# Image network of linear attention, gating with a scan, and two involutions

A Trainium2 kernel in Tile, and a series of changes to it. Each change is traced through the code, then its result is given.

The kernel sends each image through phases that hand results on through DRAM tiles such as `x1_d`, `x3_d`, `c3_d` and `strips`. Apart from the scan, the phases are software pipelines over turns: loads are issued one or two turns ahead and stores collected in one turn are issued in the next; in all of these but the last, small statistics run as generator chains moved on by `step()`. In the first involution phase `LAG` sets how many turns each stage trails the first, and `taken(name)` hands out loaded tiles in the order of loading. The tensor engine does products, transposes and part of the sums in PSUM, the vector and scalar engines evacuate and normalise, and `nc.sync` moves data. The framework derives waits from the written order of accesses to tiles, and a tag's slots limit how many of its tiles are live at once.

## The inputs

The reference program's inputs, by name, type and shape:

~~~text
x: float32 [16, 64, 64, 256]
L0_conv_Wqkv: float32 [256, 768]
L0_conv_Wout: float32 [256, 256]
L0_conv_bout: float32 [256]
L0_conv_ln_scale: float32 [256]
L0_conv_ln_bias: float32 [256]
L1_conv_ca_w1: float32 [16, 256]
L1_conv_ca_w2: float32 [256, 16]
L1_conv_lsa_w: float32 [7, 7, 2, 1]
L1_conv_A: float32 [1, 16]
L1_conv_d_w: float32 [1, 1]
L1_conv_d_b: float32 [1]
L1_conv_B_w: float32 [16, 1]
L1_conv_B_b: float32 [16]
L1_conv_C_w: float32 [16, 1]
L1_conv_C_b: float32 [16]
L1_conv_bn_gamma: float32 [256]
L1_conv_bn_beta: float32 [256]
L2_conv_Wr: float32 [256, 64]
L2_conv_br: float32 [64]
L2_conv_gamma: float32 [64]
L2_conv_beta: float32 [64]
L2_conv_mean: float32 [64]
L2_conv_var: float32 [64]
L2_conv_Ws: float32 [64, 144]
L2_conv_bs: float32 [144]
L2_conv_Wi: float32 [256, 256]
L2_conv_bi: float32 [256]
L3_conv_w_reduce: float32 [256, 64]
L3_conv_gamma: float32 [64]
L3_conv_beta: float32 [64]
L3_conv_mean: float32 [64]
L3_conv_var: float32 [64]
L3_conv_w_span: float32 [64, 784]
L3_conv_b_span: float32 [784]
~~~

## The kernel

This version passes the check below. Parts that the changes do not touch are left out, as marked.

~~~python
from contextlib import ExitStack
import numpy as np
import concourse.bass as bass
import concourse.tile as tile
from concourse import mybir
from concourse._compat import with_exitstack
F32 = mybir.dt.float32
AF = mybir.ActivationFunctionType
ALU = mybir.AluOpType
AX = mybir.AxisListType
PSUM = bass.MemoryType.PSUM
P = 128
C = 256
HW = 64
NT = HW * HW
NCH = 8
CT = 512
NB = 32
GN_EPS = 1e-5
LN_EPS = 1e-6
BN1_EPS = 1e-5
BN_EPS = 1e-3
PW = HW + 2
PR = HW // 2 + 2
TR, TC = 3, 8
NTR, NTC = 22, HW // TC
TILE_IN = (TR + 6) * (TC + 6)
TILE_OUT = TR * TC
SPAN = P + (TR - 1) * (TC + 6) + TC - 1
def involution_segments():
    cuts = sorted({-(-tap * C // 9) for tap in range(10)} | set(range(0, C + 1, 16)))
    return [(9 * o // C, 9 * o % C, o, n - o) for o, n in zip(cuts, cuts[1:])]
@with_exitstack
def network(ctx: ExitStack, tc: tile.TileContext, a: dict, out: bass.AP):
    nc = tc.nc
    NI = a["x"].shape[0]
    cp = ctx.enter_context(tc.tile_pool(name="const", bufs=1))
    small = ctx.enter_context(tc.tile_pool(name="small", bufs=3))
    dram = ctx.enter_context(tc.tile_pool(name="dram", bufs=1, space=bass.MemoryType.DRAM))
    def const(name, shape, src=None):
        t = cp.tile(shape, F32, tag=name, name=name)
        if src is not None:
            nc.sync.dma_start(out=t, in_=src)
        return t
    gates = ExitStack()
    gp = gates.enter_context(tc.tile_pool(name="gates", bufs=1))
    def gconst(name, shape):
        return gp.tile(shape, F32, tag=name, name=name)
# ... lines 49 to 62 left out
    x1_d = dram.tile([NI, 2, P, NT], F32, tag="x1_d", name="x1_d")
    x_d = dram.tile([NI, NCH, P, 2, CT], F32, tag="x_d", name="x_d")
    fac_d = dram.tile([NI * NB, P], F32, tag="fac_d", name="fac_d")
    x2_d = dram.tile([NI, NCH, P, 2, CT], F32, tag="x2_d", name="x2_d")
    x3_d = dram.tile([NI, NT, C], F32, tag="x3_d", name="x3_d")
    c3_d = dram.tile([NI, P, 2, NT], F32, tag="c3_d", name="c3_d")
    strips = dram.tile([NI, 2, HW + 9, TC + 6, NTC, P], F32, tag="strips", name="strips")
    def inv_sqrt(dst, var, eps):
        n = dst.shape[-1]
        v = small.tile([P, n], F32, tag=f"isq{n}", name="isq")
        nc.vector.tensor_scalar(v, var, eps, None, ALU.add)
        nc.gpsimd.tensor_tensor(dst, v, mhalf[:, :n], ALU.pow)
    chains = []
    def step():
        for c in list(chains):
            if next(c, c) is c:
                chains.remove(c)
    def group_norm(stats, pool):
        mv = small.tile([P, 2, 2], F32, tag="gn_mv", name="gn_mv")
# ... lines 82 to 84 left out
        pg = pool.tile([P, CT], F32, tag="sm", name="pg")
        nc.tensor.matmul(pg[:, 0:2], lhsT=gmat, rhs=mv[:, :, 0], start=True, stop=True)
        gm = small.tile([P, 2], F32, tag="gn_m", name="gn_m")
        nc.vector.tensor_copy(gm, pg[:, 0:2])
        dev = small.tile([P, 2], F32, tag="gn_d", name="gn_d")
# ... lines 90 to 93 left out
        pv = pool.tile([P, CT], F32, tag="sm", name="pv")
        nc.tensor.matmul(pv[:, 0:2], lhsT=gmat, rhs=dev, start=True, stop=True)
        rstd = small.tile([P, 2], F32, tag="gn_r", name="gn_r")
# ... lines 97 to 99 left out
    def normalised(dst, src, gm, rstd, nb):
        nc.scalar.activation(dst[:, 0], src[:, 0], AF.Identity, bias=nb[:, 0:1], scale=rstd[:, 0:1])
        nc.vector.tensor_scalar(
            dst[:, 1], src[:, 1], gm[:, 1:2], rstd[:, 1:2], ALU.subtract, ALU.mult
        )
# ... lines 105 to 111 left out
    with ExitStack() as st:
        pc = st.enter_context(tc.tile_pool(name="a_const", bufs=1))
        def aconst(name, shape, src=None):
            t = pc.tile(shape, F32, tag=name, name=name)
            if src is not None:
                nc.sync.dma_start(out=t, in_=src)
            return t
# ... lines 119 to 121 left out
        for v in (wo[:, 0], wo[:, 1], bout):
            mean = small.tile([P, 1], F32, tag="wmean", name="wmean")
# ... lines 124 to 132 left out
        slots = st.enter_context(tc.tile_pool(name="a_slots", bufs=8))
        wk = st.enter_context(tc.tile_pool(name="a_work", bufs=2))
        tr = st.enter_context(tc.tile_pool(name="a_tr", bufs=3, space=PSUM))
        mm = st.enter_context(tc.tile_pool(name="a_mm", bufs=2, space=PSUM))
        sm = st.enter_context(tc.tile_pool(name="a_sm", bufs=1, space=PSUM))
        st0, gn0, qkv, ctx_m, om, st1, mxs = {}, {}, {}, {}, {}, {}, {}
        loaded, stores = {}, []
        def load(kind, i, ch):
            if kind == "xin":
                t = []
                for k in range(2):
                    t.append(wk.tile([P, 2, C], F32, tag="xin", name="xin", bufs=4))
                    t0 = ch * CT + k * 256
                    nc.sync.dma_start(
                        out=t[k], in_=a["x"][i, t0 : t0 + 256, :].rearrange("(d p) c -> p d c", p=P)
                    )
            else:
                tag = "xn" if kind == "xn" else "x1"
                t = wk.tile([P, 2, CT], F32, tag=tag, name=kind, bufs=2 if kind == "xn" else 4)
                src = x_d[i, ch]
                if kind == "xm":
                    src = x1_d[i, :, :, ch * CT : (ch + 1) * CT].rearrange("h p t -> p h t")
                nc.sync.dma_start(out=t, in_=src)
            loaded[kind, i, ch] = t
        def entered(i, ch):
            if ch == 0:
# ... lines 159 to 169 left out
                st0[i] = wk.tile([P, 2, NCH, 6], F32, tag="st0", name="st0")
            xin = loaded.pop(("xin", i, ch))
            xc = wk.tile([P, 2, CT], F32, tag="x1", name="xc", bufs=4)
            for h in range(2):
                pt = tr.tile([P, CT], F32, tag="tr", name="pt")
# ... lines 175 to 183 left out
        def norm0(i):
            _, gm, rstd = yield from group_norm(st0.pop(i), sm)
            nb = small.tile([P, 2], F32, tag="gn_b", name="gn_b")
# ... lines 187 to 189 left out
        normal = {}
        def normalised0(i, hf, ch):
            xn = loaded.pop(("xn", i, ch))
            normalised(xn, xn, *gn0[i])
            normal[i, hf, ch] = xn
        def attended(i, hf, ch, between):
            if ch == 0:
                qa = slots.tile([P, 32, NB, 4], F32, tag="slot", name="qa")
                ka = slots.tile([P, 32, NB, 4], F32, tag="slot", name="ka")
                va = slots.tile([P, 32, 129], F32, tag="slot", name="va")
# ... lines 200 to 203 left out
            for dp in range(2):
                pq = mm.tile([P, 2, CT], F32, tag="mm", name="pq")
# ... lines 206 to 229 left out
        def tree_max(parts, halves):
            t = wk.tile([P, 1024], F32, tag="y", name="mx", bufs=3)
# ... lines 232 to 238 left out
        def context(i, hf):
# ... lines 240 to 247 left out
            pk = sm.tile([P, CT], F32, tag="sm", name="pk")
            nc.tensor.transpose(pk[:, 0:P], t[:, 0:P], ident)
            kmc = small.tile([P, 1], F32, tag="kmc", name="kmc")
            nc.vector.tensor_reduce(kmc, pk[:, 0:P], AX.X, ALU.max)
            diag = wk.tile([P, P], F32, tag="diag", name="diag")
            nc.vector.tensor_scalar(diag, ident, kmc, None, ALU.mult)
            yield
            pb = sm.tile([P, CT], F32, tag="sm", name="pb")
# ... lines 256 to 264 left out
            pctx = sm.tile([P, CT], F32, tag="sm", name="pctx")
# ... lines 266 to 270 left out
            rz = small.tile([P, 1], F32, tag="rz", name="rz")
            nc.vector.reciprocal(rz, pctx[:, 128:129])
            cs = wk.tile([P, 132], F32, tag="cs", name="cs")
# ... lines 274 to 276 left out
        def weighted(i, hf):
# ... lines 278 to 302 left out
            om[i, hf] = slots.tile([P, NB, 32, 4], F32, tag="slot", name="o")
        def output(i, hf, jg):
            qa = qkv[i, hf][0]
            pt = tr.tile([P, CT], F32, tag="tr", name="pt")
# ... lines 307 to 310 left out
            qT = wk.tile([P, CT], F32, tag="t", name="qT", bufs=4)
# ... lines 312 to 314 left out
            po = mm.tile([P, 2, CT], F32, tag="mm", name="po")
# ... lines 316 to 321 left out
            rq = small.tile([P, 2, 2, 4], F32, tag="rq", name="rq")
# ... lines 323 to 330 left out
        def projected0(i, ch):
            if ch == 0:
                st1[i] = wk.tile([P, 2, NCH, 6], F32, tag="st1", name="st1")
                mxs[i] = wk.tile([P, 2, NCH], F32, tag="mxs", name="mxs")
            x1 = loaded.pop(("x1", i, ch))
            oT = []
            for hf in range(2):
                pt = tr.tile([P, CT], F32, tag="tr", name="pt")
# ... lines 339 to 344 left out
                t = wk.tile([P, CT], F32, tag="t", name="oT", bufs=4)
# ... lines 346 to 348 left out
            py = mm.tile([P, 4, C], F32, tag="mm", name="py")
# ... lines 350 to 355 left out
            y = wk.tile([P, 4, C], F32, tag="y", name="y", bufs=3)
            nc.vector.tensor_tensor(y, py, bout.unsqueeze(1).broadcast_to([P, 4, C]), ALU.add)
            ss = small.tile([P, 4], F32, tag="ss", name="ss")
            sq = wk.tile([P, C], F32, tag="sq", name="sq", bufs=1)
# ... lines 360 to 362 left out
            rsy = small.tile([P, 4], F32, tag="rsy", name="rsy")
# ... lines 364 to 367 left out
            for h in range(2):
                pt = tr.tile([P, CT], F32, tag="tr", name="pt")
# ... lines 370 to 373 left out
                t = wk.tile([P, CT], F32, tag="t", name="yT", bufs=4)
# ... lines 375 to 387 left out
        def gate1(i):
            mv, gm, rstd = yield from group_norm(st1.pop(i), sm)
            av = small.tile([P, 2, 2], F32, tag="av", name="av")
            nc.vector.tensor_copy(av[:, :, 0], mv[:, :, 0])
            nc.vector.tensor_reduce(av[:, :, 1], mxs.pop(i), AX.X, ALU.max)
            for h in range(2):
                nc.vector.tensor_scalar(
# ... lines 395 to 398 left out
            ph = sm.tile([P, CT], F32, tag="sm", name="ph")
# ... lines 400 to 403 left out
            hr = small.tile([16, 2], F32, tag="hr", name="hr")
            nc.vector.tensor_scalar(hr, ph[0:16, 0:2], 0.0, None, ALU.max)
            hs = small.tile([16, 1], F32, tag="hs", name="hs")
            nc.vector.tensor_tensor(hs, hr[:, 0:1], hr[:, 1:2], ALU.add)
            yield
            pg = sm.tile([P, CT], F32, tag="sm", name="pgate")
# ... lines 410 to 413 left out
            gate = small.tile([P, 2], F32, tag="gate", name="gate")
# ... lines 415 to 419 left out
        def mapped(i, ch):
            xc = loaded.pop(("xm", i, ch))
            affine(xc, xc, i)
            px = mm.tile([P, 4, C], F32, tag="mm", name="px")
# ... lines 424 to 431 left out
        def jobs(n):
            m, t = divmod(n, NCH)
            i, hf = divmod(m, 2)
            def at(k):
                return 0 <= k < NI
            todo = []
            if at(i):
                todo.append(("q", i, hf, t))
            if hf == 0:
                if at(i + 1):
                    todo.append(("xin", i + 1, t))
            elif at(i - 1):
                todo.append(("x1", i - 1, t))
            if at(i - 2) and (t >= 2 if hf == 0 else t < 2):
                todo.append(("xm", i - 2, (t - 2) % NCH))
            return todo
        PARTS = ((), (), (0,), (1,), (2,), (3,), (4, 5), (6, 7))
        def loads(n):
            for job in jobs(n):
                if job[0] == "q":
                    load("xn", job[1], job[3])
                else:
                    load(*job)
        for ch in range(NCH):
            load("xin", 0, ch)
            entered(0, ch)
            for dst, src in stores:
                nc.sync.dma_start(out=dst, in_=src)
            stores.clear()
        while chains:
            step()
        loads(0)
        normalised0(0, 0, 0)
        projecting = None
        for n in range(2 * NCH * (NI + 1) + NCH + 2):
            m, t = divmod(n, NCH)
            before = divmod(m - 1, 2)
            done, stores[:] = list(stores), []
            for dst, src in done:
                nc.sync.dma_start(out=dst, in_=src)
            loads(n + 1)
            if t == 0 and 0 <= before[0] < NI:
                chains.append(context(*before))
            if t == 1 and 0 <= before[0] < NI:
                chains.append(weighted(*before))
            todo = {job[0]: job[1:] for job in jobs(n)}
            parts = [output(*before, jg) for jg in PARTS[t]] if 0 <= before[0] < NI else []
            step()
            if projecting:
                next(projecting, None)
            projecting = None
            for p in parts[:1]:
                next(p)
            if "x1" in todo:
                projecting = projected0(*todo["x1"])
                next(projecting)
            def between(dp):
                step()
                if dp == 0:
                    for p in parts:
                        if p is not parts[0]:
                            next(p)
                    for p in parts:
                        next(p, None)
                    if projecting:
                        next(projecting)
            if "q" in todo:
                attended(*todo["q"], between)
            else:
                for dp in range(2):
                    between(dp)
            for job in jobs(n + 1):
                if job[0] == "q":
                    normalised0(*job[1:])
            if "xin" in todo:
                entered(*todo["xin"])
            step()
            if "xm" in todo:
                mapped(*todo["xm"])
            step()
            if t == NCH - 1 and 0 <= before[0] < NI:
                del qkv[before], ctx_m[before]
                if m >= 3 and m % 2:
                    for k in range(2):
                        om.pop((m // 2 - 1, k), None)
    with ExitStack() as st:
        pc = st.enter_context(tc.tile_pool(name="s_const", bufs=1))
        wk = st.enter_context(tc.tile_pool(name="s_work", bufs=3))
        tr = st.enter_context(tc.tile_pool(name="s_tr", bufs=2, space=PSUM))
        mm = st.enter_context(tc.tile_pool(name="s_mm", bufs=2, space=PSUM))
        sm = st.enter_context(tc.tile_pool(name="s_sm", bufs=2, space=PSUM))
        def sconst(name, shape, src=None):
            t = pc.tile(shape, F32, tag=name, name=name)
            if src is not None:
                nc.sync.dma_start(out=t, in_=src)
            return t
# ... lines 528 to 535 left out
        with tc.tile_pool(name="s_conv", bufs=1) as pcv:
            bmask = pcv.tile([P, 7, HW], F32, tag="bmask", name="bmask")
            nc.sync.dma_start(out=bmask, in_=a["bmask"])
            lsa = pcv.tile([P, 7, 7, 2], F32, tag="lsa", name="lsa")
# ... lines 540 to 542 left out
            band = pcv.tile([P, 7, 2, HW], F32, tag="band", name="band")
            term = pcv.tile([P, 7, 2, HW], F32, tag="term", name="term")
# ... lines 545 to 566 left out
        psc = sm.tile([P, NI, NB], F32, tag="sm", name="psc")
# ... lines 568 to 592 left out
        for ch in range(NCH):
            for b in range(0, NI, 8):
                n = min(8, NI - b)
                pr = tr.tile([P, CT], F32, tag="tr", name="pr")
# ... lines 597 to 601 left out
                rows = wk.tile([40, CT], F32, tag="rows", name="rows")
                nc.scalar.copy(rows[0 : 5 * n], pr[0 : 5 * n, :])
                pa = tr.tile([P, CT], F32, tag="tr", name="pa")
                pbc = mm.tile([P, 2, CT], F32, tag="mm", name="pbc")
# ... lines 606 to 609 left out
                da = wk.tile([P, CT], F32, tag="da", name="da")
                nc.scalar.activation(da, pa, AF.Exp)
                hst = wk.tile([P, CT], F32, tag=f"hst{b}", name="hst", bufs=2)
# ... lines 613 to 618 left out
                hc = wk.tile([P, CT], F32, tag="hc", name="hc")
                nc.vector.tensor_tensor(hc, hst, pbc[:, 1, :], ALU.mult)
                pys = tr.tile([P, CT], F32, tag="tr", name="pys")
# ... lines 622 to 633 left out
        for k in range(0, NI * NB, P):
            n = min(P, NI * NB - k)
            pt = tr.tile([P, CT], F32, tag="tr", name="pt")
# ... lines 637 to 639 left out
            fr = wk.tile([P, P], F32, tag="fr", name="fr")
# ... lines 641 to 643 left out
        for i in range(NI):
            st2 = wk.tile([P, 2, NCH, 6], F32, tag="st2", name="st2")
            for ch in range(NCH):
                tk = slice(ch * CT, (ch + 1) * CT)
                x1 = wk.tile([P, 2, CT], F32, tag="x1", name="x1", bufs=4)
                nc.sync.dma_start(out=x1, in_=x1_d[i, :, :, tk].rearrange("h p t -> p h t"))
                pf = wk.tile([P, CT], F32, tag="pf", name="pf", bufs=4)
# ... lines 651 to 683 left out
    def folded(pool, name, mean, var, gamma, beta, shift):
        v = pool.tile([P, 5], F32, tag=f"{name}_v", name="v")
# ... lines 686 to 691 left out
        sb = pool.tile([P, 3], F32, tag=f"{name}_sb", name="sb")
# ... lines 693 to 700 left out
    def scaled(pool, psum, w, rstd, gm, n, tag):
        t = pool.tile([P, 2, n], F32, tag=tag, name=tag)
        for h in range(2):
            nc.vector.tensor_scalar(t[:, h], w[:, h], rstd[:, h : h + 1], None, ALU.mult)
        pm = psum.tile([P, CT], F32, tag="sm", name="pm")
# ... lines 706 to 713 left out
    with ExitStack() as st:
        pc = st.enter_context(tc.tile_pool(name="b_const", bufs=1))
        wk = st.enter_context(tc.tile_pool(name="b_work", bufs=2))
        xs_p = st.enter_context(tc.tile_pool(name="b_xs", bufs=6))
        pd_p = st.enter_context(tc.tile_pool(name="b_pd", bufs=2))
        tr = st.enter_context(tc.tile_pool(name="b_tr", bufs=2, space=PSUM))
        sm = st.enter_context(tc.tile_pool(name="b_sm", bufs=1, space=PSUM))
        pwp = st.enter_context(tc.tile_pool(name="b_pw", bufs=3, space=PSUM))
        acc = st.enter_context(tc.tile_pool(name="b_acc", bufs=2, space=PSUM))
        gmb = {}
        def bconst(name, shape, src=None):
            t = pc.tile(shape, F32, tag=name, name=name)
            if src is not None:
                nc.sync.dma_start(out=t, in_=src)
            return t
# ... lines 729 to 746 left out
        def load(name, shape, *parts, bufs=2):
            t = wk.tile(shape, F32, tag=name, name=name, bufs=bufs)
            for dst, src in parts:
                nc.sync.dma_start(out=dst(t), in_=src)
            loaded.append((name, t))
        def taken(name):
            n = [k for k, _ in loaded].index(name)
            return loaded.pop(n)[1]
        def load_layer1(i, rc):
            tks = [slice(g * 2048 + rc * 256, g * 2048 + rc * 256 + 256) for g in range(2)]
            load("x1", [P, 2, 2, 256], *(
                (lambda t, g=g: t[:, :, g], x1_d[i, :, :, tks[g]].rearrange("h p t -> p h t"))
                for g in range(2)
            ))
            load("pf", [P, 2, 256], *(
                (lambda t, g=g: t[:, g], facr[i, tks[g]].partition_broadcast(P)) for g in range(2)
            ))
        def load_centred(i, rc):
            x3n = x3_d[i].rearrange("(g r w) c -> g w r c", g=2, w=HW)
            load("xc", [P, 4, C], *(
                (lambda t, g=g: t[g * HW : (g + 1) * HW], x3n[g][:, rc * 4 : rc * 4 + 4])
                for g in range(2)
            ))
        def end_of_layer1(i, rc):
            if rc == 0:
                st0[i] = wk.tile([P, 2, NCH, 6], F32, tag="st0", name="st0")
            x1, pf = taken("x1"), taken("pf")
            zs = [wk.tile([P, 2, 256], F32, tag="z", name="z", bufs=1), pf]
            for h, z in enumerate(zs):
                nc.vector.scalar_tensor_tensor(
                    z, x1[:, h], gm1[:, i, h : h + 1], pf, ALU.subtract, ALU.mult
                )
            yield
            x2 = wk.tile([P, 2, CT], F32, tag="x2", name="x2")
            for h, z in enumerate(zs):
                nc.scalar.activation(
                    z, z, AF.Relu, bias=bnp[:, 1, h : h + 1], scale=ab[:, 0, i, h : h + 1]
                )
                nc.gpsimd.tensor_tensor(
                    x2[:, h].rearrange("p (t g) -> p g t", g=2), z, x1[:, h], ALU.add
                )
            stores.append((x2_d[i, rc], x2))
            yield
            for h in range(2):
                nc.vector.bn_stats(st0[i][:, h, rc, :], x2[:, h])
            if rc == NCH - 1:
                chains.append(norm2(i))
        def norm2(i):
            _, gm, rstd = yield from group_norm(st0.pop(i), sm)
            wrs = wk.tile([P, 2, 64], F32, tag="wrs", name="wrs")
            w = wk.tile([P, 2, C], F32, tag="wis", name="wis")
# ... lines 798 to 801 left out
            pm = sm.tile([P, CT], F32, tag="sm", name="pm")
# ... lines 803 to 809 left out
            b2 = small.tile([64, 1], F32, tag="b2", name="b2")
            nc.vector.tensor_scalar(b2, pm[0:64, 2:3], sb2[0:64, 2:3], sb2[0:64, 1:2], ALU.mult, ALU.add)
            bis = small.tile([P, 2], F32, tag="bis", name="bis")
            nc.vector.tensor_tensor(bis, bi, pm[:, 0:2], ALU.subtract)
            gn2[i] = (wrs, b2, w, bis)
        def projected(i, rc):
            _, _, w, bis = gn2[i]
            x2 = taken("x2p")
            for fh in range(2):
                px = tr.tile([P, CT], F32, tag="tr", name="px")
                for h in range(2):
                    nc.tensor.matmul(
                        px, lhsT=w[:, h, fh * P : (fh + 1) * P], rhs=x2[:, h],
                        start=(h == 0), stop=(h == 1),
                    )
                nc.scalar.activation(
                    lines[:, fh, rc * 4 + 1 : rc * 4 + 5, 2 : 2 * HW + 2],
                    px.rearrange("p (r t) -> p r t", t=P),
                    AF.Identity, bias=bis[:, fh : fh + 1],
                )
            if rc == NCH - 1:
                cols = pad[:, :, :, 1 : HW + 1, :]
                nc.scalar.copy(cols[:, :, 0:1, :, 1], cols[:, :, 32:33, :, 0])
                nc.scalar.copy(cols[:, :, 33:34, :, 0], cols[:, :, 1:2, :, 1])
        def reduced2(i, rc):
            wrs, b2, _, _ = gn2[i]
            rt = rts[rc % 2]
            x2 = taken("x2r")
            pr = sm.tile([P, CT], F32, tag="sm", name="pr")
            for h in range(2):
                nc.tensor.matmul(
                    pr[0:64, :], lhsT=wrs[:, h, :], rhs=x2[:, h], start=(h == 0), stop=(h == 1)
                )
            nc.scalar.activation(rt[0:64, :], pr[0:64, :], AF.Relu, bias=b2, scale=sb2[0:64, 0:1])
            return x2, rt
        def weights(rt, oh):
            pw = pwp.tile([P, 4, 72], F32, tag="pw", name="pw")
            for r in range(4):
                nc.tensor.matmul(
                    pw[:, r], lhsT=rt[:, r * P : (r + 1) * P], rhs=ws[:, oh * 72 : oh * 72 + 72],
                    start=True, stop=True,
                )
            return pw
        def patches(i, rc, between):
            xs = []
            for j in range(3):
                t = xs_p.tile([P, 6, C + 8], F32, tag="xs", name="xs")
                for e in range(0, 6, 2):
                    pt = tr.tile([P, 2, C], F32, tag="tr", name="pt")
                    for k in range(2):
                        for h in range(2):
                            nc.tensor.transpose(
                                pt[:, k, h * P : (h + 1) * P],
                                lines[:, h, rc * 4 + e + k, 2 * j : 2 * j + P], ident,
                            )
                    nc.scalar.copy(t[:, e : e + 2, 0:C], pt)
                if j:
                    nc.scalar.copy(xs[-1][:, :, C:], t[:, :, 0:8])
                xs.append(t)
                if j == 0:
                    between()
            nc.scalar.copy(xs[2][:, 0:5, C:], xs[0][:, 1:6, 0:8])
            return xs
        ON_PE = 2
        def residual(x2):
            los = []
            for oh in range(2):
                lo = acc.tile([P, 4, P], F32, tag="acc", name="lo")
                los.append(lo)
                n = 0 if oh else ON_PE
                for r in [*range(n, 4), *range(n)]:
                    part = x2[:, oh, r * P : (r + 1) * P]
                    if r < n:
                        nc.tensor.matmul(lo[:, r, :], lhsT=part, rhs=ident, start=(r == 0), stop=False)
                    else:
                        nc.tensor.transpose(lo[:, r, :], part, ident)
            return los
        def products(oh, pw, xs):
            pd = pd_p.tile([P, 4, P, 9], F32, tag="pd", name="pd")
            for tap, c0, o, n in segments:
                if o // P != oh:
                    continue
                di, dj = tap // 3, tap % 3
                w0 = o // 16 * 9 - oh * 72
                nc.vector.tensor_tensor(
                    pd[:, :, o - oh * P : o - oh * P + n, :],
                    xs[dj][:, di : di + 4, c0 : c0 + 9 * n].rearrange("p r (f k) -> p r f k", k=9),
                    pw[:, :, w0 : w0 + 9].unsqueeze(2).broadcast_to([P, 4, n, 9]),
                    ALU.mult,
                )
            return pd
        def sums(oh, pd, lo, x3):
            n = 0 if oh else ON_PE
            half = x3[:, n:, oh * P : (oh + 1) * P]
            nc.vector.tensor_reduce(half, pd[:, n:], AX.X, ALU.add)
            nc.vector.tensor_tensor(half, half, lo[:, n:], ALU.add)
        def sums_on_tensor(pd, lo):
            for k in range(9):
                nc.tensor.matmul(
                    lo[:, 0:ON_PE], lhsT=ident, rhs=pd[:, 0:ON_PE, :, k], start=False, stop=(k == 8)
                )
        def turned(i, rc, x3):
            c3 = wk.tile([P, 2, 2, 256], F32, tag="c3", name="c3", bufs=2)
            for oh in range(2):
                pt = tr.tile([P, 4, P], F32, tag="tr", name="pt")
                for r in range(4):
                    nc.tensor.transpose(pt[:, r, :], x3[:, r, oh * P : (oh + 1) * P], ident)
                nc.scalar.copy(
                    c3[:, oh], pt.rearrange("p r t -> p (r t)").rearrange("p (t g) -> p g t", g=2)
                )
            x3n = x3_d[i].rearrange("(g r w) c -> g w r c", g=2, w=HW)
            for g in range(2):
                stores.append((x3n[g][:, rc * 4 : rc * 4 + 4], x3[g:P:2]))
            for h in range(2):
                stores.append((
                    c3_d[i, :, h].rearrange("p (g t) -> p g t", g=2)[
                        :, :, rc * 256 : rc * 256 + 256
                    ],
                    c3[:, h],
                ))
            return c3
        def statistics3(i, rc, c3):
            if rc == 0:
                st3[i] = wk.tile([P, 2, NCH, 6], F32, tag="st3", name="st3")
            for oh in range(2):
                nc.vector.bn_stats(st3[i][:, oh, rc, :], c3[:, oh].rearrange("p g t -> p (g t)"))
            if rc == NCH - 1:
                chains.append(norm3(i))
        def norm3(i):
            _, gm, rstd = yield from group_norm(st3.pop(i), sm)
            nc.vector.tensor_copy(gm3[:, i, :], gm)
            nc.vector.tensor_copy(rs3[:, i, :], rstd)
            gmb[i] = wk.tile([P, C], F32, tag="gmb", name="gmb", bufs=1)
            dg = wk.tile([P, 2, P], F32, tag="dg", name="dg", bufs=1)
# ... lines 944 to 946 left out
            pb = sm.tile([P, CT], F32, tag="sm", name="pb")
# ... lines 948 to 951 left out
        def centred(i, rc):
# ... lines 953 to 956 left out
            for g in range(2):
                r0 = 3 + 32 * g + 4 * rc
                for tj in range(NTC):
                    lo, hi = max(0, tj * TC - 3), min(HW, tj * TC + TC + 3)
                    c0 = lo - tj * TC + 3
                    for h in range(2):
                        stores.append((
                            strips[i, h, r0 : r0 + 4, c0 : c0 + hi - lo, tj, :].rearrange(
                                "r w c -> w r c"
# ... lines 966 to 968 left out
        LAG = (0, 9, 17, 27)
        TURNS = NI * NCH + LAG[3]
        def jobs(n):
            at = [divmod(n - lag, NCH) for lag in LAG]
            return [(i, rc) if 0 <= i < NI else None for i, rc in at]
        def loads(n):
            end, proj, _, cen = jobs(n)
            if end:
                load_layer1(*end)
            if proj:
                load("x2p", [P, 2, CT], (lambda t: t, x2_d[proj[0], proj[1]]))
            inv = jobs(n + 1)[2]
            if inv:
                load("x2r", [P, 2, CT], (lambda t: t, x2_d[inv[0], inv[1]]), bufs=3)
            if cen:
                load_centred(*cen)
        loads(0)
        ahead, made, ending, last_end = None, None, None, None
        for n in range(TURNS):
            end, proj, inv, cen = jobs(n)
            nxt = jobs(n + 1)[2]
            done, stores[:] = list(stores), []
            for dst, src in done:
                nc.sync.dma_start(out=dst, in_=src)
            if n + 1 < TURNS:
                loads(n + 1)
            now, ahead = ahead, None
            last_end, ending = ending, end_of_layer1(*end) if end else None
            if ending:
                next(ending)
            if last_end:
                next(last_end, None)
            if inv:
                w1 = weights(now[1], 1)
                x3 = wk.tile([P, 4, C], F32, tag="x3", name="x3", bufs=3)
            if made:
                nc.scalar.copy(made[2][:, 0:ON_PE, 0:P], made[3][:, 0:ON_PE])
            step()
            for kind in (0, 1) if nxt and nxt[1] == 0 else (1, 0):
                if kind == 0 and proj:
                    projected(*proj)
                if kind == 1 and nxt:
                    x2r, rt = reduced2(*nxt)
                    ahead = [x2r, rt]
                    ahead.append(patches(*nxt, lambda: ahead.append(weights(rt, 0))))
                if kind == 1 and inv:
                    los = residual(now[0])
                    pd = products(0, now[2], now[3])
                    sums_on_tensor(pd, los[0])
                step()
            if ending:
                next(ending)
            c3 = turned(*made[:3]) if made else None
            step()
            if inv:
                pd1 = products(1, w1, now[3])
                sums(0, pd, los[0], x3)
            if made:
                statistics3(*made[:2], c3)
            step()
            if inv:
                sums(1, pd1, los[1], x3)
            made = (*inv, x3, los[0]) if inv else None
            step()
            if cen:
                centred(*cen)
        for dst, src in stores:
            nc.sync.dma_start(out=dst, in_=src)
    gates.close()
    with ExitStack() as st:
        pc = st.enter_context(tc.tile_pool(name="c_const", bufs=1))
        wk = st.enter_context(tc.tile_pool(name="c_work", bufs=2))
        wm_p = st.enter_context(tc.tile_pool(name="c_wm", bufs=4))
        sm = st.enter_context(tc.tile_pool(name="c_sm", bufs=2, space=PSUM))
        wg = st.enter_context(tc.tile_pool(name="c_wg", bufs=3, space=PSUM))
        def cconst(name, shape, src=None):
            t = pc.tile(shape, F32, tag=name, name=name)
            if src is not None:
                nc.sync.dma_start(out=t, in_=src)
            return t
        wr3 = cconst("wr3", [P, 2, 64], a["w_reduce"].rearrange("(h p) f -> p h f", p=P))
# ... lines 1050 to 1053 left out
        spanb = cconst("spanb", [P, 16 * TILE_OUT], a["spanb"])
        gpar = cconst("gpar", [P, 2], a["gpar"])
        sb3 = folded(pc, "l3", "L3_mean", "L3_var", "L3_gamma", "L3_beta", None)
        rt = cconst("rt3", [P, TR, TC, NTR, NTC])
        nc.gpsimd.memset(rt, 0.0)
        red = {}
        def load_reduced(tp, i):
            nr = min(2 * TR, HW - tp * TR)
            c3 = wk.tile([P, 2, 2 * TR * HW], F32, tag="c3", name="c3")
            nc.sync.dma_start(
                out=c3[:, :, 0 : nr * HW], in_=c3_d[i, :, :, tp * TR * HW : (tp * TR + nr) * HW]
            )
            return c3
        def reduced(i, tp, c3):
            if tp == 0:
                w, pm = scaled(
                    wk, sm, wr3t.rearrange("p h k f -> p h (k f)"), rs3[:, i], gm3[:, i], P, "wr"
                )
                b3 = small.tile([P, 1], F32, tag="b3", name="b3")
                nc.vector.tensor_scalar(b3, pm[:, 0:1], sb3[:, 2:3], sb3[:, 1:2], ALU.mult, ALU.add)
                red[i] = (w, b3)
            w, b3 = red[i]
            nr = min(2 * TR, HW - tp * TR)
            pr = sm.tile([P, 2 * TR, TC, NTC], F32, tag="sm", name="pr")
            prf = pr.rearrange("k r a b -> k (r a b)")
            for h in range(2):
                nc.tensor.matmul(
                    prf[:, 0 : nr * HW], lhsT=w[:, h, :], rhs=c3[:, h, 0 : nr * HW],
                    start=(h == 0), stop=(h == 1),
                )
            src = prf.rearrange("k (r t c) -> k r t c", t=NTC, c=TC)
            for oi in range(TR):
                rows = range(oi, nr, TR)
                nc.scalar.activation(
                    rt[:, oi, :, tp : tp + len(rows), :],
                    src[:, oi : rows[-1] + 1 : TR].rearrange("k r t c -> k c r t"),
                    AF.Relu, bias=b3, scale=sb3[:, 0:1],
                )
        rto = rt.rearrange("k a b t u -> k (a b) (t u)")
        NTL = NTR * NTC
        def matrices(h):
            wm = []
            for q in range(4):
                w = wm_p.tile([P, NTL, 2 * TILE_OUT], F32, tag="wm", name="wm")
                wm.append(w)
                for n in range(12):
                    pk = wg.tile([P, 2, CT], F32, tag="wg", name="pk")
                    pkv = pk[:, :, 0 : 2 * NTL].rearrange("p b (m t) -> p b m t", m=2)
                    for m in range(2):
                        for b in range(2):
                            gg, o = divmod(n * 4 + b * 2 + m, TILE_OUT)
                            s0 = SPAN - P - (o // TC * (TC + 6) + o % TC)
                            half = slice(b * 64, b * 64 + 64)
                            nc.tensor.matmul(
                                pkv[:, b, m],
                                lhsT=span[half, h * 8 + q * 2 + gg, s0 : s0 + P],
                                rhs=rto[half, o, :],
                                start=True, stop=True,
                            )
                    g0 = (h * 8 + q * 2) * TILE_OUT + n * 4
                    dst = w[:, :, n * 4 : n * 4 + 4].rearrange("p t (b m) -> p b m t", b=2)
                    if n % 12 in (1, 3, 6, 8, 10):
                        for m in range(4):
                            nc.scalar.activation(
                                dst[:, m // 2, m % 2], pkv[:, m // 2, m % 2], AF.Identity,
                                bias=spanb[:, g0 + m : g0 + m + 1],
                            )
                    else:
                        nc.vector.tensor_tensor(
                            dst, pkv,
                            spanb[:, g0 : g0 + 4].rearrange("p (b m) -> p b m", b=2).unsqueeze(
                                3
                            ).broadcast_to([P, 2, 2, NTL]),
                            ALU.add,
                        )
            return wm
        def rows_of(td):
            nl = min(3, (HW - td * TR) // 2)
            return nl, slice(td * TR * HW, td * TR * HW + nl * P)
        def load_patches(i, h, td):
            xws = []
            for ti in range(td, td + 2):
                xw = wk.tile([P, NTC, P], F32, tag="xw", name="xw", bufs=6)
                nc.sync.dma_start(
                    out=xw.rearrange("p t c -> p (t c)"),
                    in_=strips[i, h].rearrange("r w t c -> (r w) (t c)")[
                        ti * TR * (TC + 6) : ti * TR * (TC + 6) + P
                    ],
                )
                xws.append(xw)
            return xws
        def load_residual(i, h, td):
            nl, tk = rows_of(td)
            ot = wk.tile([P, 3, P], F32, tag="ot", name="ot", bufs=3)
            nc.sync.dma_start(
                out=ot[:, 0:nl, :],
                in_=x3_d[i, tk, h * P : (h + 1) * P].rearrange("(l p) c -> p l c", p=P),
            )
            return ot
        def involution7(h, td, wm, msk, xws):
            ex = wk.tile([P, 2, TR * HW], F32, tag="ex", name="ex")
            pa = wg.tile([P, 2, CT], F32, tag="wg", name="pa")
            for k in range(2):
                pav = pa[:, k, 0 : 2 * TR * HW].rearrange("c (g a w) -> c (g a) w", g=2, w=HW)
                for tj in range(NTC):
                    for q in range(4):
                        nc.tensor.matmul(
                            pav[32 * q : 32 * q + 32, :, tj * TC : (tj + 1) * TC],
                            lhsT=xws[k][0:TILE_IN, tj, 32 * q : 32 * q + 32],
                            rhs=wm[q][0:TILE_IN, (td + k) * NTC + tj, :].rearrange(
                                "p (g w) -> p g w", w=TC
                            ),
                            start=True, stop=True,
                        )
                pag = pa[:, k, 0 : 2 * TR * HW].rearrange("c (g t) -> c g t", g=2)
                nc.scalar.activation(ex[:, k], pag[:, 0], AF.Identity, scale=msk[:, h, 0:1])
                nc.vector.scalar_tensor_tensor(
                    ex[:, k], pag[:, 1], msk[:, h, 1:2], ex[:, k], ALU.mult, ALU.add
                )
            return ex
        def finished(i, h, td, ex, ot):
            nl, tk = rows_of(td)
            po = sm.tile([P, 3, P], F32, tag="sm", name="po")
            exf = ex.rearrange("c k t -> c (k t)")
            for l in range(nl):
                nc.tensor.transpose(po[:, l, :], exf[:, l * P : (l + 1) * P], ident)
            nc.vector.tensor_tensor(ot[:, 0:nl, :], po[:, 0:nl, :], ot[:, 0:nl, :], ALU.add)
            return (
                out[i].rearrange("r w c -> (r w) c")[tk, h * P : (h + 1) * P].rearrange(
                    "(l p) c -> p l c", p=P
                ),
                ot[:, 0:nl, :],
            )
        turns = [(i, h, td) for i in range(NI) for h in range(2) for td in range(0, NTR, 2)]
        for tp in range(0, NTR, 2):
            reduced(0, tp, load_reduced(tp, 0))
        pats = [load_patches(*t) for t in turns[:2]]
        res = [load_residual(*turns[0])]
        cs, last, store = {}, None, None
        for n, (i, h, td) in enumerate(turns):
            if h == 0 and td == 0:
                msk = small.tile([P, 2, 2], F32, tag="msk", name="msk")
                for k in range(2):
                    nc.vector.tensor_scalar(msk[:, k, :], gpar, rs3[:, i, k : k + 1], None, ALU.mult)
            if n + 2 < len(turns):
                pats.append(load_patches(*turns[n + 2]))
            if n + 1 < len(turns):
                res.append(load_residual(*turns[n + 1]))
                i1, h1, td1 = turns[n + 1]
                if h1 == 1 and i1 + 1 < NI:
                    cs[i1 + 1, td1] = load_reduced(td1, i1 + 1)
            if store:
                nc.sync.dma_start(out=store[0], in_=store[1])
            if td == 0:
                wm = matrices(h)
            ex = involution7(h, td, wm, msk, pats.pop(0))
            if last:
                store = finished(*last)
            if h == 1 and i + 1 < NI:
                reduced(i + 1, td, cs.pop((i + 1, td)))
            last = (i, h, td, ex, res.pop(0))
        if store:
            nc.sync.dma_start(out=store[0], in_=store[1])
        store = finished(*last)
        nc.sync.dma_start(out=store[0], in_=store[1])
def scan_rows(v):
    t = np.zeros((8, 5, 3, 8, 16), np.float32)
    for i in range(8):
        for row, n, name in (
            (0, 0, "A"), (1, 1, "B_w"), (2, 1, "B_b"), (3, 2, "C_w"), (4, 2, "C_b")
        ):
            t[i, row, n, i] = v[f"L1_conv_{name}"].reshape(16)
    return t.reshape(40, 3 * P)
# ... lines 1227 to 1233 left out
def span_bias(b):
    rows = span_rows(b)[0]
    shifts = [oi * (TC + 6) + oj for oi in range(TR) for oj in range(TC)]
    t = np.stack([rows[:, SPAN - P - s : SPAN - s] for s in shifts], 1)
    return t.transpose(2, 0, 1).reshape(P, 16 * TILE_OUT)
def layouts(v):
    def cols(t):
        return t.reshape(2, P).T
# ... lines 1242 to 1285 left out
def kernel(**inputs):
# ... lines 1287 to 1290 left out
    for name, v in layouts({k: np.asarray(v) for k, v in inputs.items()}).items():
        v = np.ascontiguousarray(v)
        arrays[f"in_{name}"] = v
        aps[name] = nc.dram_tensor(f"in_{name}", v.shape, F32, kind="ExternalInput").ap()
    n = inputs["x"].shape[0]
    out = nc.dram_tensor("out_0", (n, HW, HW, C), F32, kind="ExternalOutput").ap()
# ... lines 1297 to 1301 left out
~~~

## The check

Each version is built for the chip and then run in the instruction-level simulator with its race detector on. The run must end, and the outputs must be finite and agree with the reference within bounds. A version can fail by a data race (a PSUM bank conflict among them), a semaphore race, a deadlock, NaN or inf, wrong values, a read of memory that it has not written, or a refusal by the build. The simulator fills memory that was never written with NaN and refuses most reads of bytes that still belong to an earlier tile. Tile gives a tile its slot at its first write; tiles of one tag take their slots in the order in which the code first writes them, while other ready work may be reordered; a deadlock over slots is found when the kernel is built.

## Change 1, to the kernel above

~~~diff
--- before.py
+++ after.py
@@ -870,7 +870,7 @@
                     between()
             nc.scalar.copy(xs[2][:, 0:5, C:], xs[0][:, 1:6, 0:8])
             return xs
-        ON_PE = 2
+        ON_PE = 1
         def residual(x2):
             los = []
             for oh in range(2):
@@ -972,26 +972,26 @@
             at = [divmod(n - lag, NCH) for lag in LAG]
             return [(i, rc) if 0 <= i < NI else None for i, rc in at]
         def loads(n):
-            end, proj, _, cen = jobs(n)
-            if end:
-                load_layer1(*end)
+            end, proj, _, _ = jobs(n)
             if proj:
                 load("x2p", [P, 2, CT], (lambda t: t, x2_d[proj[0], proj[1]]))
             inv = jobs(n + 1)[2]
             if inv:
                 load("x2r", [P, 2, CT], (lambda t: t, x2_d[inv[0], inv[1]]), bufs=3)
-            if cen:
-                load_centred(*cen)
+            if end:
+                load_layer1(*end)
         loads(0)
         ahead, made, ending, last_end = None, None, None, None
         for n in range(TURNS):
             end, proj, inv, cen = jobs(n)
             nxt = jobs(n + 1)[2]
             done, stores[:] = list(stores), []
+            loads(n + 1)
             for dst, src in done:
                 nc.sync.dma_start(out=dst, in_=src)
-            if n + 1 < TURNS:
-                loads(n + 1)
+            nxt_cen = jobs(n + 1)[3]
+            if nxt_cen:
+                load_centred(*nxt_cen)
             now, ahead = ahead, None
             last_end, ending = ending, end_of_layer1(*end) if end else None
             if ending:
@@ -1001,25 +1001,31 @@
             if inv:
                 w1 = weights(now[1], 1)
                 x3 = wk.tile([P, 4, C], F32, tag="x3", name="x3", bufs=3)
+            step()
+            def prepare():
+                x2r, rt = reduced2(*nxt)
+                ahead = [x2r, rt]
+                ahead.append(patches(*nxt, lambda: ahead.append(weights(rt, 0))))
+                return ahead
+            if nxt and nxt[1]:
+                ahead = prepare()
+            step()
             if made:
                 nc.scalar.copy(made[2][:, 0:ON_PE, 0:P], made[3][:, 0:ON_PE])
-            step()
-            for kind in (0, 1) if nxt and nxt[1] == 0 else (1, 0):
-                if kind == 0 and proj:
-                    projected(*proj)
-                if kind == 1 and nxt:
-                    x2r, rt = reduced2(*nxt)
-                    ahead = [x2r, rt]
-                    ahead.append(patches(*nxt, lambda: ahead.append(weights(rt, 0))))
-                if kind == 1 and inv:
-                    los = residual(now[0])
-                    pd = products(0, now[2], now[3])
-                    sums_on_tensor(pd, los[0])
-                step()
             if ending:
                 next(ending)
+            if inv:
+                los = residual(now[0])
             c3 = turned(*made[:3]) if made else None
             step()
+            if proj:
+                projected(*proj)
+            if inv:
+                pd = products(0, now[2], now[3])
+                sums_on_tensor(pd, los[0])
+            step()
+            if nxt and not nxt[1]:
+                ahead = prepare()
             if inv:
                 pd1 = products(1, w1, now[3])
                 sums(0, pd, los[0], x3)
~~~

The change sets `ON_PE` to 1, reorders the loads around the `done` stores, and rearranges the turn so that `prepare`, `residual`, `turned` and `projected` run in a new order. Two things are to be checked: whether `patches` reads each row of `lines` between the right two `projected` writes, and whether the copy from `made[3]` into `x3` precedes both `turned` and the reuse of that `acc` slot.

Turn n projects job n - 9 and prepares job n - 16. `projected(i, rc)` writes rows 4rc + 1 to 4rc + 4 of `lines`; at rc = 7 the copies through `cols` fill rows 0 and 33. `patches(i, rc)` reads rows 4rc to 4rc + 5. For rc = 0 the turn projects (i, 7), and `if nxt and not nxt[1]:` stands below `projected(*proj)`. For rc >= 1 it projects (i + 1, rc - 1), which ends at row 4rc, and `if nxt and nxt[1]:` stands above. Higher rows are rewritten only in later turns.

The copy from `made[3]` stands above `residual(now[0])`, the next writer of tag `acc`, and above `turned`. With `ON_PE = 1` it fills row 0 of the first half of `x3`; `sums` fills the other seven blocks. By the Trainium skill (PSUM — Partial Sum Buffer) the matmul with `start=(r == 0)` clears bits, not data, so the three earlier transposes survive.

Each job is still loaded once, and an `x2_d` chunk is stored at least seven turns before either load reads it.

Verdict: it passes the check.

Result: the version passed the check.

## Change 2, on top of change 1

~~~diff
--- before.py
+++ after.py
@@ -972,7 +972,9 @@
             at = [divmod(n - lag, NCH) for lag in LAG]
             return [(i, rc) if 0 <= i < NI else None for i, rc in at]
         def loads(n):
-            end, proj, _, _ = jobs(n)
+            end, proj, _, cen = jobs(n)
+            if end:
+                load_layer1(*end)
             if proj:
                 load("x2p", [P, 2, CT], (lambda t: t, x2_d[proj[0], proj[1]]))
             inv = jobs(n + 1)[2]
~~~

The change adds a `load_layer1(*end)` call at the head of `loads`, where the call at its end remains. Two things are to be checked: whether `taken("x1")` and `taken("pf")` give `end_of_layer1` the tiles of its own job, and whether the two slots of each of these tags suffice for all tiles loaded before their last access.

`loads` now runs `load_layer1(*end)` at its head and once more at its end, with the same `end`. Every job appends two entries named "x1" and two named "pf" to `loaded`, and `end_of_layer1` takes one of each. `taken(name)` pops the first match, so job k works on entry k, which was loaded for job k // 2. Job 0 is right. Job (0, 1) computes from the tokens and factors of chunk 0, yet appends `(x2_d[i, rc], x2)` with rc = 1. Job (1, 0) takes entry 8, which is chunk 4 of image 0, and applies `gm1[:, i, h : h + 1]` of image 1 to it.

Both tags have two slots. An entry's last accesses are in the second part of `end_of_layer1`, at the `AF.Relu` activation and the `nc.gpsimd.tensor_tensor(` that adds `x1`. Those need no later entry, and other ready work may pass a waiting load, so no circle closes; entries never taken are free after their load.

The build succeeds, and the `x2p` and `x2r` loads read wrong chunks from `x2_d`, so the outputs are wrong.

Verdict: it gives wrong values.

Result: the version gave wrong values.

~~~text
output 0 (16, 64, 64, 256): relative error 1.409e+00 (under 2e-2 is asked for); farthest at (9, 26, 23, 11): 35.076568603515625 for -34.14818572998047
~~~

## Change 3, to the kernel above

~~~diff
--- before.py
+++ after.py
@@ -1185,37 +1185,38 @@
                 ot[:, 0:nl, :],
             )
         turns = [(i, h, td) for i in range(NI) for h in range(2) for td in range(0, NTR, 2)]
-        for tp in range(0, NTR, 2):
-            reduced(0, tp, load_reduced(tp, 0))
-        pats = [load_patches(*t) for t in turns[:2]]
-        res = [load_residual(*turns[0])]
-        cs, last, store = {}, None, None
-        for n, (i, h, td) in enumerate(turns):
-            if h == 0 and td == 0:
-                msk = small.tile([P, 2, 2], F32, tag="msk", name="msk")
-                for k in range(2):
-                    nc.vector.tensor_scalar(msk[:, k, :], gpar, rs3[:, i, k : k + 1], None, ALU.mult)
-            if n + 2 < len(turns):
-                pats.append(load_patches(*turns[n + 2]))
-            if n + 1 < len(turns):
-                res.append(load_residual(*turns[n + 1]))
-                i1, h1, td1 = turns[n + 1]
-                if h1 == 1 and i1 + 1 < NI:
-                    cs[i1 + 1, td1] = load_reduced(td1, i1 + 1)
+        with tc.manual_schedule():
+            for tp in range(0, NTR, 2):
+                reduced(0, tp, load_reduced(tp, 0))
+            pats = [load_patches(*t) for t in turns[:2]]
+            res = [load_residual(*turns[0])]
+            cs, last, store = {}, None, None
+            for n, (i, h, td) in enumerate(turns):
+                if h == 0 and td == 0:
+                    msk = small.tile([P, 2, 2], F32, tag="msk", name="msk")
+                    for k in range(2):
+                        nc.vector.tensor_scalar(msk[:, k, :], gpar, rs3[:, i, k : k + 1], None, ALU.mult)
+                if n + 2 < len(turns):
+                    pats.append(load_patches(*turns[n + 2]))
+                if n + 1 < len(turns):
+                    res.append(load_residual(*turns[n + 1]))
+                    i1, h1, td1 = turns[n + 1]
+                    if h1 == 1 and i1 + 1 < NI:
+                        cs[i1 + 1, td1] = load_reduced(td1, i1 + 1)
+                if store:
+                    nc.sync.dma_start(out=store[0], in_=store[1])
+                if td == 0:
+                    wm = matrices(h)
+                ex = involution7(h, td, wm, msk, pats.pop(0))
+                if last:
+                    store = finished(*last)
+                if h == 1 and i + 1 < NI:
+                    reduced(i + 1, td, cs.pop((i + 1, td)))
+                last = (i, h, td, ex, res.pop(0))
             if store:
                 nc.sync.dma_start(out=store[0], in_=store[1])
-            if td == 0:
-                wm = matrices(h)
-            ex = involution7(h, td, wm, msk, pats.pop(0))
-            if last:
-                store = finished(*last)
-            if h == 1 and i + 1 < NI:
-                reduced(i + 1, td, cs.pop((i + 1, td)))
-            last = (i, h, td, ex, res.pop(0))
-        if store:
+            store = finished(*last)
             nc.sync.dma_start(out=store[0], in_=store[1])
-        store = finished(*last)
-        nc.sync.dma_start(out=store[0], in_=store[1])
 def scan_rows(v):
     t = np.zeros((8, 5, 3, 8, 16), np.float32)
     for i in range(8):
~~~

The change puts the last phase's turns, from the first `reduced` calls to the final store, inside `tc.manual_schedule()`, with the statements in their former order. Two things are to be checked: whether each `load_patches` finds free `xw` slots among six in the written order, and whether each `load_residual` finds a free `ot` slot among three when the pending `store` is issued after it.

Each `load_patches` writes two `xw` tiles. Four are written before the loop and two in turn 0, which fills the six slots. In turn n >= 1 the load for turn n + 2 reuses the slots of turn n - 1, whose last reads are the matmuls of `involution7` in turn n - 1, above the load. The tag `xw` is served in written order.

Tag `ot` has three slots. The tile of turn 0 is written before the loop, that of turn 1 in turn 0, and that of turn 2 in turn 1. In turn 1 `store = finished(*last)` adds into the tile of turn 0 and leaves its store pending.

Before it issues that store, turn 2 reaches `res.append(load_residual(*turns[n + 1]))`, which writes a fourth `ot` tile. The tiles of turns 1 and 2 still await `finished`, and that of turn 0 awaits `nc.sync.dma_start(out=store[0], in_=store[1])`, written below the load. Inside `tc.manual_schedule()` the store cannot overtake. The load waits for the slot, the slot for the store, and the store for its place behind the load: a deadlock at build.

Verdict: it deadlocks.

Result: the version deadlocked.

~~~text
DeadlockException: Deadlock detected!
Tile ot_54951 (needed by I-54952, InstDMACopy from kernel.py::1148) is waiting for a slot of tag 'ot' (without tag= or offset=, a tile's tag is its name) of pool 'c_work' (bufs=3); all of that tag's slots are held by ot_54433, ot_54442, ot_54870.
If the tiles on a line above must be live at the same time, raise bufs= for their tag or give some of them another tag.
  line 1298, in kernel: with tile.TileContext(nc) as tc:
~~~

## Change 4, on top of change 1

~~~diff
--- before.py
+++ after.py
@@ -1191,37 +1191,38 @@
                 ot[:, 0:nl, :],
             )
         turns = [(i, h, td) for i in range(NI) for h in range(2) for td in range(0, NTR, 2)]
-        for tp in range(0, NTR, 2):
-            reduced(0, tp, load_reduced(tp, 0))
-        pats = [load_patches(*t) for t in turns[:2]]
-        res = [load_residual(*turns[0])]
-        cs, last, store = {}, None, None
-        for n, (i, h, td) in enumerate(turns):
-            if h == 0 and td == 0:
-                msk = small.tile([P, 2, 2], F32, tag="msk", name="msk")
-                for k in range(2):
-                    nc.vector.tensor_scalar(msk[:, k, :], gpar, rs3[:, i, k : k + 1], None, ALU.mult)
-            if n + 2 < len(turns):
-                pats.append(load_patches(*turns[n + 2]))
-            if n + 1 < len(turns):
-                res.append(load_residual(*turns[n + 1]))
-                i1, h1, td1 = turns[n + 1]
-                if h1 == 1 and i1 + 1 < NI:
-                    cs[i1 + 1, td1] = load_reduced(td1, i1 + 1)
+        with tc.manual_schedule():
+            for tp in range(0, NTR, 2):
+                reduced(0, tp, load_reduced(tp, 0))
+            pats = [load_patches(*t) for t in turns[:2]]
+            res = [load_residual(*turns[0])]
+            cs, last, store = {}, None, None
+            for n, (i, h, td) in enumerate(turns):
+                if h == 0 and td == 0:
+                    msk = small.tile([P, 2, 2], F32, tag="msk", name="msk")
+                    for k in range(2):
+                        nc.vector.tensor_scalar(msk[:, k, :], gpar, rs3[:, i, k : k + 1], None, ALU.mult)
+                if n + 2 < len(turns):
+                    pats.append(load_patches(*turns[n + 2]))
+                if n + 1 < len(turns):
+                    res.append(load_residual(*turns[n + 1]))
+                    i1, h1, td1 = turns[n + 1]
+                    if h1 == 1 and i1 + 1 < NI:
+                        cs[i1 + 1, td1] = load_reduced(td1, i1 + 1)
+                if store:
+                    nc.sync.dma_start(out=store[0], in_=store[1])
+                if td == 0:
+                    wm = matrices(h)
+                ex = involution7(h, td, wm, msk, pats.pop(0))
+                if last:
+                    store = finished(*last)
+                if h == 1 and i + 1 < NI:
+                    reduced(i + 1, td, cs.pop((i + 1, td)))
+                last = (i, h, td, ex, res.pop(0))
             if store:
                 nc.sync.dma_start(out=store[0], in_=store[1])
-            if td == 0:
-                wm = matrices(h)
-            ex = involution7(h, td, wm, msk, pats.pop(0))
-            if last:
-                store = finished(*last)
-            if h == 1 and i + 1 < NI:
-                reduced(i + 1, td, cs.pop((i + 1, td)))
-            last = (i, h, td, ex, res.pop(0))
-        if store:
+            store = finished(*last)
             nc.sync.dma_start(out=store[0], in_=store[1])
-        store = finished(*last)
-        nc.sync.dma_start(out=store[0], in_=store[1])
 def scan_rows(v):
     t = np.zeros((8, 5, 3, 8, 16), np.float32)
     for i in range(8):
~~~

On the rearranged involution loop, the change wraps the last phase's turns in `tc.manual_schedule()` and keeps the order of the statements inside. Two things are to be checked: whether the `ot` tile that `load_residual` writes for turn `n + 1` can get its slot before the pending `store` is issued, and whether the `c3` tiles held in `cs` fit their two slots in the written order.

Three `ot` slots serve tiles that live from `load_residual` to the store. Before the loop the tile of turn 0 is written; turns 0 and 1 write those of turns 1 and 2. `last` is None in turn 0, so the first `finished` runs in turn 1, on the tile of turn 0, and its store is pending when turn 2 starts. At that point 3 of 3 slots are held: one tile awaits its store and two await `finished`.

In turn 2 `res.append(load_residual(*turns[n + 1]))` writes the tile of turn 3, and `if store:` is written only after it. With the written order kept, the load cannot start until a slot is free, no slot is free until that store has read the tile of turn 0, and the store cannot be issued before the load. The circle is closed and the build stops.

`c3` is not at fault. `cs` gets its first tile in turn 10, for `turns[11]`; from then on each load reuses the slot of a tile that `reduced` read in an earlier turn or before the loop, so two slots suffice.

Verdict: it deadlocks.

Result: the version deadlocked.

~~~text
DeadlockException: Deadlock detected!
Tile ot_54951 (needed by I-54952, InstDMACopy from kernel.py::1154) is waiting for a slot of tag 'ot' (without tag= or offset=, a tile's tag is its name) of pool 'c_work' (bufs=3); all of that tag's slots are held by ot_54433, ot_54442, ot_54870.
If the tiles on a line above must be live at the same time, raise bufs= for their tag or give some of them another tag.
  line 1304, in kernel: with tile.TileContext(nc) as tc:
~~~

## Change 5, on top of change 1

~~~diff
--- before.py
+++ after.py
@@ -1191,37 +1191,38 @@
                 ot[:, 0:nl, :],
             )
         turns = [(i, h, td) for i in range(NI) for h in range(2) for td in range(0, NTR, 2)]
-        for tp in range(0, NTR, 2):
-            reduced(0, tp, load_reduced(tp, 0))
-        pats = [load_patches(*t) for t in turns[:2]]
-        res = [load_residual(*turns[0])]
-        cs, last, store = {}, None, None
-        for n, (i, h, td) in enumerate(turns):
-            if h == 0 and td == 0:
-                msk = small.tile([P, 2, 2], F32, tag="msk", name="msk")
-                for k in range(2):
-                    nc.vector.tensor_scalar(msk[:, k, :], gpar, rs3[:, i, k : k + 1], None, ALU.mult)
-            if n + 2 < len(turns):
-                pats.append(load_patches(*turns[n + 2]))
-            if n + 1 < len(turns):
-                res.append(load_residual(*turns[n + 1]))
-                i1, h1, td1 = turns[n + 1]
-                if h1 == 1 and i1 + 1 < NI:
-                    cs[i1 + 1, td1] = load_reduced(td1, i1 + 1)
+        with tc.manual_schedule():
+            for tp in range(0, NTR, 2):
+                reduced(0, tp, load_reduced(tp, 0))
+            pats = [load_patches(*t) for t in turns[:2]]
+            res = [load_residual(*turns[0])]
+            cs, last, store = {}, None, None
+            for n, (i, h, td) in enumerate(turns):
+                if h == 0 and td == 0:
+                    msk = small.tile([P, 2, 2], F32, tag="msk", name="msk")
+                    for k in range(2):
+                        nc.vector.tensor_scalar(msk[:, k, :], gpar, rs3[:, i, k : k + 1], None, ALU.mult)
+                if n + 2 < len(turns):
+                    pats.append(load_patches(*turns[n + 2]))
+                if store:
+                    nc.sync.dma_start(out=store[0], in_=store[1])
+                if n + 1 < len(turns):
+                    res.append(load_residual(*turns[n + 1]))
+                    i1, h1, td1 = turns[n + 1]
+                    if h1 == 1 and i1 + 1 < NI:
+                        cs[i1 + 1, td1] = load_reduced(td1, i1 + 1)
+                if td == 0:
+                    wm = matrices(h)
+                ex = involution7(h, td, wm, msk, pats.pop(0))
+                if last:
+                    store = finished(*last)
+                if h == 1 and i + 1 < NI:
+                    reduced(i + 1, td, cs.pop((i + 1, td)))
+                last = (i, h, td, ex, res.pop(0))
             if store:
                 nc.sync.dma_start(out=store[0], in_=store[1])
-            if td == 0:
-                wm = matrices(h)
-            ex = involution7(h, td, wm, msk, pats.pop(0))
-            if last:
-                store = finished(*last)
-            if h == 1 and i + 1 < NI:
-                reduced(i + 1, td, cs.pop((i + 1, td)))
-            last = (i, h, td, ex, res.pop(0))
-        if store:
+            store = finished(*last)
             nc.sync.dma_start(out=store[0], in_=store[1])
-        store = finished(*last)
-        nc.sync.dma_start(out=store[0], in_=store[1])
 def scan_rows(v):
     t = np.zeros((8, 5, 3, 8, 16), np.float32)
     for i in range(8):
~~~

The change wraps the last phase's turns in `tc.manual_schedule()` and issues the pending `store` after `load_patches` but before `load_residual`. Two things are to be checked: whether the last access to the `ot` tile three turns back precedes the `load_residual` that reuses its slot, and whether the `xw`, `c3`, `ex` and `wm` tiles likewise get their slots in the written order.

In turn n the pending `store` comes from `finished(*last)` of turn n - 1, whose `last` was turn n - 2. It reads the `ot` tile of turn n - 2 and now stands above `load_residual(*turns[n + 1])`. That load needs the slot of turn n - 2, because the three slots hold turns n - 2, n - 1 and n. Turn 2 is the first to need a reused slot, and it stores tile 0 before it loads tile 3. The last two stores follow the loop, so each turn's region of `out` is written once.

The load of `xw` for turn n + 2 reuses two of six slots, last read by `involution7` of turn n - 1. A `c3` tile is loaded one turn before its `reduced`, and the slot that it takes was read by `reduced` at least one turn earlier, or before the loop, where load and read alternate. `ex` of turn n needs the slot of turn n - 2, read by `finished` in turn n - 1. `matrices(h)` rewrites the four `wm` slots at `td == 0`, after the previous `involution7`. Every release precedes its reuse in written order.

Verdict: it passes the check.

Result: the version passed the check.

## Change 6, on top of change 5

~~~diff
--- before.py
+++ after.py
@@ -1211,6 +1211,8 @@
                     i1, h1, td1 = turns[n + 1]
                     if h1 == 1 and i1 + 1 < NI:
                         cs[i1 + 1, td1] = load_reduced(td1, i1 + 1)
+                if store:
+                    nc.sync.dma_start(out=store[0], in_=store[1])
                 if td == 0:
                     wm = matrices(h)
                 ex = involution7(h, td, wm, msk, pats.pop(0))
~~~

The change adds an `if store:` DMA between the loads and `matrices(h)`, and leaves the one before `load_residual` in place. Two things are to be checked: whether every access to an `ot` tile comes before the `load_residual` that needs its slot among three, and whether the writes that each turn makes to one region of `out` are ordered and carry the same values.

A turn with a pending `store` now issues it twice: once above `load_residual` and once below it, above `matrices(h)`. Both DMAs read the same `ot` tile, so the tile's last access is the second. When turn 2 begins, the three `ot` slots hold the tiles of turns 0, 1 and 2; `finished` ran on tile 0 in turn 1, and tiles 1 and 2 have yet to reach it. The first store of tile 0 is issued, but tile 0 is not released, since the added store still has to read it.

`load_residual` then writes the tile of turn 3 and finds no free slot. Under `tc.manual_schedule()` the added store keeps its place behind that load. The load waits for the slot of tile 0, that slot waits for the second store, and the second store waits for the load, so the build ends in a deadlock.

The doubled write to `out` would not by itself change the values: nothing writes the tile between the two DMAs, so both carry the same values to the same region in whichever order they land.

Verdict: it deadlocks.

Result: the version deadlocked.

~~~text
DeadlockException: Deadlock detected!
Tile ot_54952 (needed by I-54953, InstDMACopy from kernel.py::1154) is waiting for a slot of tag 'ot' (without tag= or offset=, a tile's tag is its name) of pool 'c_work' (bufs=3); all of that tag's slots are held by ot_54433, ot_54442, ot_54870.
If the tiles on a line above must be live at the same time, raise bufs= for their tag or give some of them another tag.
  line 1306, in kernel: with tile.TileContext(nc) as tc:
~~~
